# A change to a kernel

A Trainium2 kernel in raw Bass. Each change is traced through the code before it is run; then its result is given, and at the end why.

## The inputs

From the reference program:

~~~python
kernel_name = 'mk_lm_tower_d1_tok_ids512_r4_4382d6'
~~~

The reference program's inputs, by name, type and shape:

~~~text
x: int32 [2, 1024]
L0_tok_emb_weight: float32 [125, 128]
L0_tok_conv_weight: float32 [128, 1, 2]
L0_attn_w_qkv: float32 [1536, 128]
L0_attn_u_qkv: float32 [128]
L0_attn_sigma_qkv: float32 []
L0_attn_w_out: float32 [128, 512]
L0_attn_b_out: float32 [128]
L0_attn_u_out: float32 [512]
L0_attn_sigma_out: float32 []
L0_attn_temperature: float32 []
L0_ffn_controller: float32 [128, 16, 4]
L0_ffn_f1: float32 [128, 16, 4, 32]
L0_ffn_f2: float32 [16, 4, 32, 128]
~~~

## The kernel

This version passes the check below. Parts that the changes do not touch are left out, as marked.

~~~python
import numpy as np
from contextlib import ExitStack
import concourse.bass as bass
from concourse import mybir
F32 = mybir.dt.float32
F32R = mybir.dt.float32r
BF16 = mybir.dt.bfloat16
I32 = mybir.dt.int32
# ... lines 9 to 15 stand in the diff
H, DH = 8, 64
NT = SEQ // P
TILES = B * NT
# ... lines 19 to 22 left out
CW = 2 * P
HALF = SEQ // 2
GROUP = 16
ES = 64
F = 32
PAIRS = B * SEQ // (2 * GROUP)
GROUPS = 2 * PAIRS
PPT = PAIRS // TILES
NK = ES * F // P
QMAX = 127.0
ROUND = 12582912.0
NEG = -3.0e38
# ... lines 35 to 41 stand in the diff
            return ctx.enter_context(nc.sbuf_tensor(name, shape, dt))
        def sem(name):
# ... lines 44 to 49 stand in the diff
        ones = sb("ones", [P, P])
# ... lines 51 to 54 left out
        emb_sb = sb("emb_sb", [P, D])
        conv_sb = sb("conv_sb", [P, 2, D])
        quant = sb("quant", [P, 3 * D])
        table = sb("table", [P, 2, D])
        qs = sb("qs", [P, 8])
        wv_sb = sb("wv_sb", [P, H * DH])
        wo_sb = sb("wo_sb", [P, H // 2, D])
# ... lines 62 to 67 stand in the diff
        x2 = sb("x2", [P, TILES, D])
        x2t = sb("x2t", [P, B * SEQ])
        xt = sb("xt", [P, SEQ])
# ... lines 71 to 73 left out
        q_st = sb("q_st", [P, 2, SEQ], F32R)
        k_hi = sb("k_hi", [P, 2, SEQ], F32R)
        k_lo = sb("k_lo", [P, 2, SEQ], F32R)
        v_all = sb("v_all", [P, NT, H, P], F32R)
        v_slot = sb("v_slot", [P, 2, NT, P], F32R)
# ... lines 79 to 84 left out
        arena = sb("arena", [P, 8 * SEQ])
# ... lines 86 to 90 left out
        one_hot = [probs_flat[:, 2 * SEQ * b:2 * SEQ * b + SEQ + 1] for b in range(B)]
        x2_flat = x2[:, :, :].rearrange("p t d -> p (t d)")
        tok_sb = [x2_flat[:, SEQ * b:SEQ * (b + 1)].bitcast(I32) for b in range(B)]
# ... lines 94 to 104 stand in the diff
        o_pair = arena[:, 6 * SEQ:8 * SEQ].rearrange("p (s n) -> p s n", s=2)
        inter_p = arena[:, :].rearrange("p (j d) -> p j d", d=D)
        v_flat = v_all[:, :, :, :].rearrange("p t h c -> p (t h c)").bitcast(F32)
# ... lines 108 to 114 left out
        logits = arena[:, 0:SEQ]
        wait_passed = sem("wait_passed")
# ... lines 117 to 124 stand in the diff
        setup_pe = sem("setup_pe")
        setup_act = sem("setup_act")
        setup_pool = sem("setup_pool")
        one_hot_ready = sem("one_hot_ready")
        h_mm = sem("h_mm")
        h_ready = sem("h_ready")
# ... lines 131 to 137 left out
        xt_done = sem("xt_done")
# ... lines 139 to 144 stand in the diff
        work_mm = sem("work_mm")
        work_hi = sem("work_hi")
        work_read = sem("work_read")
# ... lines 148 to 183 left out
        N_CONST = 14
        def wait_apart(engine, semaphore, value):
            engine.wait_ge(semaphore, value)
            engine.sem_inc(wait_passed, 1)
# ... lines 188 to 194 stand in the diff
        LAST = {**SUM, (1, 3): "t0", (1, 5): "t1", (1, 7): "l0"}
        PAIR_WORK = [FIRST, MID, MID, SWITCH, AGAIN, MID, MID, LAST, {}]
# ... lines 197 to 207 stand in the diff
        def transposes_bank(t, a, drain):
            return 2 * (t - 1) + a if drain and t > 0 else TRANS + a
        def int_bank(c, q):
            return 4 * ((c + 1) % 2) + q
        def int_parts(c, q):
            experts = inter_t.rearrange("p j (u e) -> p e j u", u=2)
            return (experts[:, 16 * c + q:16 * c + 16:4, :, :],
# ... lines 215 to 221 stand in the diff
                self.index = p + i
                self.step0 = 2 * SPH * p + 2 * SPH * i
                self.chunk0 = 2 * CPH * p + 2 * CPH * i
                self.head_pair = p + i % 4
# ... lines 226 to 232 stand in the diff
                return self.use(*next(x for x in self.work if self.work[x] == kind))
            def high(self, k, t):
# ... lines 235 to 245 left out
        def _(pool):
# ... lines 247 to 267 left out
            pool.wait_ge(const_ready, count[0])
            const(pool.affine_select(out=quad[:, :], in_=quad[:, :], compare_op=ALU.is_ge, fill=0.0,
# ... lines 270 to 282 stand in the diff
                pool.tensor_tensor(rstd[:, tiles], rstd[:, tiles], powers[:, 0:tiles.stop - tiles.start], ALU.pow
# ... lines 284 to 286 left out
            pool.wait_ge(setup_dve, SETUP_RATIO)
            pool.tensor_tensor(norm_sb[:, 26:28], norm_sb[:, 24:26], powers[:, 2 * NT:2 * NT + 2],
                               ALU.pow).then_inc(setup_pool, 1)
            def add_bias(b):
# ... lines 291 to 298 stand in the diff
                pool.wait_ge(x2_done, 4 * j + 4)
                pool.tensor_copy(quarter(x2_hi, j), x2[:, 4 * j:4 * j + 4, :]).then_inc(x2_hi_done, 1)
# ... lines 301 to 317 left out
            def divide(pair):
                for k in range(2):
                    for t in range(SPH):
# ... lines 321 to 328 left out
                        if k == 1 and t < 2 and pair.i > 0:
# ... lines 330 to 332 left out
                            half = slice(t * HALF, (t + 1) * HALF)
                            pool.tensor_tensor(o_pair[:, 0, half], o_pair[:, 0, half], o_pair[:, 1, half],
                                               ALU.add).then_inc(o_summed, 1)
                        if (k, t) == (1, 4) and pair.i == 7:
                            pool.wait_ge(scores_ready, B * SPB - SPH)
# ... lines 338 to 343 stand in the diff
            pool.wait_ge(work_mm, Pair(7).use_of("l0"))
# ... lines 345 to 354 left out
        def _(sp):
            sp.dma_start(emb_sb[0:VOCAB, :], emb).then_inc(tables_loaded, 16)
# ... lines 357 to 363 stand in the diff
                             ).then_inc(w_loaded, 16)
            def head_part(k, which):
                rows = slice(DH * k, DH * (k + 1))
                for part in range(2):
                    half = slice(DH * part, DH * (part + 1))
                    for dst, w, low in ((q_st, 0, part), (k_hi, 1, 0), (k_lo, 1, 1)):
                        if w == which:
                            sp.dma_start(dst[half, k, :].bitcast(F32), pair_qk[rows, w, low, :]
                                         ).then_inc(qk_loaded[k], 16)
            def head_qk(k):
                head_part(k, 0)
                head_part(k, 1)
# ... lines 376 to 398 stand in the diff
                    sp.dma_start(o_pair[side, part, :], o_slot[DH * part:DH * (part + 1), k, :]
                                 ).then_inc(o_moved[k], 16)
# ... lines 401 to 415 stand in the diff
                    wait_apart(sp, work_mm, pair.use_of("k1"))
                    weights(pair.head_pair + 2)
                    wait_apart(sp, qk_split, 4 * pair.index + 4)
                    wait_apart(sp, scores_ready, pair.step0 + SPH)
# ... lines 420 to 433 left out
        def _(pe):
            def embed(c):
                b, bank = c // 2, c if c < 2 else WORK
                for t in range(4 * (c % 2), 4 * (c % 2) + 4):
                    dst = ps[:, bank, (t % 4) * P:(t % 4 + 1) * P]
                    pe.matmul(dst, one_hot[b][:, t * P:(t + 1) * P], table[:, 0, :], start=True, stop=False)
# ... lines 440 to 460 stand in the diff
                if t % 4 == 3:
# ... lines 462 to 492 stand in the diff
                own = t // 4
                for c in (1 - own, own):
                    bank = ps[:, SCORES + 2 * (t % 2) + c, :]
                    q = q_st[:, k, t * P:(t + 1) * P]
                    half = slice(c * HALF, (c + 1) * HALF)
# ... lines 498 to 502 left out
            def transposes(n, t, a, bank, begins):
# ... lines 504 to 508 left out
                for q in range(4):
                    col = (4 * a + q) * P
# ... lines 511 to 522 stand in the diff
                        ins = pe.matmul(ps[:, PV_BANK, 0:CW], v_slot[:, slot, jt, :], src[:, c_local % 2, jt, :],
                                        start=jt == 0 and src is pt_hi, stop=jt == NT - 1 and src is pt_lo)
                if quarter == 3:
                    ins.then_inc(pv_done, 1)
            def lagging(pair, k, t, drain=False):
                n = pair.step0 + k * SPH + t
                fresh = pair.i == 0 and k == 0
                tr = not (fresh and t < T_LAG) and not (drain and t >= T_LAG)
                late = t - PV_LAG - (t % 2 == 0)
                pv = not (fresh and late < 0) and not (drain and late >= 0)
# ... lines 533 to 550 stand in the diff
                    ins = pe.matmul(ps[u * ES:(u + 1) * ES, bank, :], ctrl_sb[:, :],
                                    x2_pairs[:, b * PAIRS // 2:(b + 1) * PAIRS // 2, u, :], start=True, stop=True)
                return ins
            def project_output(src, weights, c, bank):
                for j in range(4):
                    tile = 4 * c + j
                    ins = pe.matmul(ps[:, bank, j * P:(j + 1) * P], src[:, tile * P:(tile + 1) * P], weights,
                                    start=True, stop=True)
                return ins
            def work(pair, k, t):
# ... lines 561 to 578 stand in the diff
                    if kind[0] == "x":
                        pe.wait_ge(xhat_done, 2 * NT)
# ... lines 581 to 677 left out
            for i in range(TILES):
# ... lines 679 to 683 left out
                for j in range(PPT):
                    ins = pe.matmul(ps[32 * j:32 * (j + 1), i % 4, 0:D], perm[:, PPT * i + j, :],
                                    inter_p[:, PPT * i + j, :], start=True, stop=True, tile_position=(0, 32 * j))
# ... lines 687 to 718 stand in the diff
                if which == 0:
                    return act.activation(dst, ps[:, WORK, :], ACT.Copy, scale=q_scale)
                return act.activation(dst, ps[:, WORK, :], ACT.Copy)
# ... lines 722 to 744 stand in the diff
                    high_values(int(kind[1]), WORK).then_inc(work_hi, 1)
                elif kind[0] == "e":
                    tiles = slice(4 * int(kind[1]), 4 * int(kind[1]) + 4)
                    act.activation(h_sb[:, tiles, :], ps[:, WORK, :].rearrange("p (t d) -> p t d", d=D),
                                   ACT.Relu).then_inc(h_ready, 1)
# ... lines 750 to 781 left out
            def exponentials(pair, k, t):
                n = pair.step0 + k * SPH + t
                act.wait_ge(max_done, n + 1)
                if not (pair.i == 0 and k == 0 and t < 4):
                    act.wait_ge(pt_ready, 2 * n - 6)
                act.activation(probs[:, t % 4, :].rearrange("p (a c) -> p a c", a=2),
                               ps[:, SCORES + 2 * (t % 2):SCORES + 2 * (t % 2) + 2, :], ACT.Exp,
                               bias=neg_max[:, t % 4:t % 4 + 1],
                               accum_out=row_sum[:, t % 4:t % 4 + 1]).then_inc(exp_done, 1)
            def pair_steps(pair):
# ... lines 792 to 800 stand in the diff
                    act.wait_ge(taken_mm, i + 1)
                    act.activation(taken[:, :, 8 * i:8 * i + 8].rearrange("p e g -> p g e"),
                                   ps[:, TAKEN + i % 4, :].rearrange("p (g e) -> p g e", e=ES),
                                   ACT.Copy).then_inc(taken_done, 1)
# ... lines 805 to 811 stand in the diff
                               ).then_inc(x2t_done, 1)
# ... lines 813 to 828 left out
        def _(dve):
            count = [0]
            def link(ins):
                count[0] += 1
                ins.then_inc(setup_dve, 1)
                dve.wait_ge(setup_dve, count[0])
            link(dve.memset(qs[:, :], 0.0))
# ... lines 836 to 857 stand in the diff
                dve.memset(one_hot[b][:, 0:1], 0.0).then_inc(one_hot_ready, 1)
# ... lines 859 to 870 stand in the diff
                first, end = NORMS[g]
                for t in range(first, end):
                    dve.wait_ge(stat_done, TILES_BEFORE[g] + t - first + 1)
                    ins = dve.bn_aggr(mv[:, t, :], stats[:, t, :])
                ins.then_inc(setup_norm, 1)
                dve.wait_ge(setup_norm, g + 1)
                dve.tensor_scalar(rstd[:, first:end], mv[:, first:end, 1], EPS, None, ALU.add).then_inc(aggr_done, 1)
            def normalise_tile(t, dst, done):
                dve.tensor_scalar(dst, h_sb[:, t, :], mv[:, t, 0:1], rstd[:, t:t + 1],
                                  ALU.subtract, ALU.mult).then_inc(done, 1)
            for g in range(2):
                dve.wait_ge(h_ready, g + 1)
# ... lines 883 to 930 stand in the diff
            def break_ties(b, bank):
                return dve.tensor_tensor(of_batch(logit, b), ps[:, bank, :].rearrange("p (j t) -> p j t", t=GROUP),
                                         tie[:, :].unsqueeze(1).broadcast_to([P, PAIRS // 2, GROUP]), ALU.add)
            def largest(b):
                dve.tensor_reduce(of_batch(group_max, b), of_batch(logit, b), AXX, ALU.max).then_inc(choose, 1)
# ... lines 936 to 973 left out
            def work(pair, k, t):
# ... lines 975 to 977 left out
                if kind[0] == "s":
                    dve.wait_ge(work_mm, pair.use(k, t))
# ... lines 980 to 990 stand in the diff
                fresh = pair.i == 0 and k == 0
                if (fresh and t < T_LAG) or (drain and t >= T_LAG):
# ... lines 993 to 1005 left out
            def maxima(pair, k, t):
                n = pair.step0 + k * SPH + t
                dve.wait_ge(scores_ready, n + 1)
                dve.tensor_reduce(neg_max[:, t % 4:t % 4 + 1],
                                  ps[:, SCORES + 2 * (t % 2):SCORES + 2 * (t % 2) + 2, :].rearrange(
                                      "p a c -> p (a c)"), AXX, ALU.max, negate=True).then_inc(max_done, 1)
            def pair_steps(pair):
                for k in range(2):
                    for t in range(SPH):
                        maxima(pair, k, t)
# ... lines 1016 to 1021 stand in the diff
                        if pair.i == 0:
# ... lines 1023 to 1066 left out
                    dve.tensor_copy(*int_parts(c, q)).then_inc(int_right, 1)
# ... lines 1068 to 1076 stand in the diff
    import concourse.bacc as bacc
    from concourse.bass_utils import run_bass_kernel_spmd
    a = {k: np.asarray(v) for k, v in inputs.items()}
# ... lines 1080 to 1098 stand in the diff
        "b_out": a["L0_attn_b_out"].reshape(1, D),
        "controller": a["L0_ffn_controller"].reshape(D, ES),
# ... lines 1101 to 1113 left out
~~~

## The check

Each version is built for the chip and then run in the instruction-level simulator with its race detector on. The run must end, and the outputs must be finite and agree with the reference within bounds. A version can fail by a data race, a semaphore race, a deadlock, NaN or inf, wrong values, a read of memory that it has not written, or a refusal by the build. The simulator fills memory that was never written with NaN and refuses most reads of bytes that still belong to an earlier tile. The race detector takes semaphore waits and drains, with what follows from them, as order. Queue order serves between TensorE's matmuls and transposes, except in the row-tile case below; on another engine it does not order a compute instruction's write after an earlier compute instruction's read, whatever the distance. It also counts as data races, when nothing orders them, two engines on one PSUM bank and 32-partition quadrant, reads included; two matmuls from different row tiles of one tiling mode into one bank and quadrant; and two Pool instructions in which different Q7 cores both read or both write the same 16 partitions, the cores being counted from each operand's start partition. A wait on an engine's compute instruction covers its earlier compute instructions. Most reads of SBUF or PSUM bytes last written under another tensor's name are refused, padding included.

## Change 1, to the kernel above

~~~diff
--- before.py
+++ after.py
@@ -9,7 +9,6 @@
 ALU = mybir.AluOpType
 ACT = mybir.ActivationFunctionType
 AXX = mybir.AxisListType.X
-MAX_OVER_PARTITIONS = bass.bass_isa.ReduceOp.max
 P = 128
 B, SEQ, D = 2, 1024, 128
 VOCAB = 125
@@ -35,7 +34,7 @@
 EPS = 1e-5
 TIE = 1e-6 / (GROUP - 1)
 T_LAG, PV_LAG = 3, 5
-def layer_kernel(nc, tok, emb, conv, w_pairs, wv, wqkv_rows, u_qkv, wo_pairs, wo_twice, wo_rows, u_out,
+def layer_kernel(nc, tok, emb, conv, w_pairs, w_twice, wv, wqkv_rows, u_cols, wo_pairs, wo_twice, wo_rows,
                  sigma_qkv, sigma_out, temperature, b_out, controller, f1, f2, out):
     with ExitStack() as ctx:
         def sb(name, shape, dt=F32):
@@ -44,6 +43,8 @@
             return ctx.enter_context(nc.semaphore(name))
         ps = ctx.enter_context(nc.psum_tensor("ps", [P, 8, 512], F32))
         SCORES, TRANS, PV_BANK, WORK = 0, 4, 6, 7
+        top = ps[:, 3, 0:VOCAB]
+        v_ps, u2_ps, square_ps = ps[:, 3, 256:269], ps[:, 3, 272:277], ps[:, 3, 288:292]
         ident = sb("ident", [P, P])
         ident_b = sb("ident_b", [P, P], BF16)
         neg_diag = sb("neg_diag", [P, P], BF16)
@@ -62,6 +63,7 @@
         wo_last = sb("wo_last", [P, 2, D])
         sig = sb("sig", [P, 3])
         norm_sb = sb("norm_sb", [P, 32])
+        u_sb = sb("u_sb", [P, 1 + H // 2])
         w_slot = sb("w_slot", [P, 2, P])
         b_sb = sb("b_sb", [P, D])
         h_sb = sb("h_sb", [P, TILES, D])
@@ -94,11 +96,10 @@
         hidden = probs_flat[:, 0:2 * SEQ].rearrange("p (k g) -> p k g", g=GROUPS)
         result = probs_flat[:, 2 * SEQ:4 * SEQ].rearrange("p (t d) -> p t d", d=D)
         perm = x2t[:, :].rearrange("p (j t) -> p j t", t=2 * GROUP)
-        wu_sb = arena[:, 0:12 * P].rearrange("p (t d) -> p t d", d=D)
+        wt_sb = arena[:, 0:8 * P].rearrange("p (i w c) -> p i w c", w=2, c=P)
         wr_sb = arena[:, 12 * P:24 * P].rearrange("p (t d) -> p t d", d=D)
         wor_sb = arena[:, 24 * P:24 * P + H * DH]
-        wou_sb = arena[:, 28 * P:28 * P + H * DH]
-        uo_row, u_row = xt[:, 0:H * DH], xt[:, H * DH:H * DH + D]
+        twice_sb = arena[:, 28 * P:32 * P].rearrange("p (w k c) -> p w k c", w=2, k=2)
         x_hat = [arena[:, 4 * SEQ:5 * SEQ].rearrange("p (t d) -> p t d", d=D), x2[:, NT:TILES, :]]
         pair_qk = arena[:, 0:4 * SEQ].rearrange("p (w l n) -> p w l n", w=2, l=2)
         o_slot = arena[:, 4 * SEQ:6 * SEQ].rearrange("p (s n) -> p s n", s=2)
@@ -117,8 +118,11 @@
         const_ready = sem("const_ready")
         tok_loaded = [sem(f"tok_loaded{b}") for b in range(B)]
         tables_loaded = sem("tables_loaded")
-        wqkv_loaded = sem("wqkv_loaded")
-        wout_loaded = sem("wout_loaded")
+        wt_loaded = sem("wt_loaded")
+        proj_loaded = sem("proj_loaded")
+        twice_loaded = sem("twice_loaded")
+        rows_loaded = sem("rows_loaded")
+        sig_loaded = sem("sig_loaded")
         attn_loaded = sem("attn_loaded")
         ffn_loaded = sem("ffn_loaded")
         setup_dve = sem("setup_dve")
@@ -139,6 +143,9 @@
         v_mm = sem("v_mm")
         v_hi_done = sem("v_hi_done")
         v_lo_done = sem("v_lo_done")
+        first_mm = sem("first_mm")
+        first_hi = sem("first_hi")
+        first_lo = sem("first_lo")
         w_loaded = sem("w_loaded")
         qk_loaded = [sem(f"qk_loaded{i}") for i in range(2)]
         vs_loaded = [sem(f"vs_loaded{i}") for i in range(2)]
@@ -188,7 +195,8 @@
         SUM = {(1, 2): "s0", (1, 4): "s1"}
         QK = {(0, 3): "q0", (0, 5): "q1", (0, 7): "k0", (1, 1): "k1"}
         MID = {**QK, **SUM}
-        FIRST = {(0, 0): "e2", (0, 1): "e3", **QK}
+        FIRST = {(0, 0): "e2", (0, 1): "e3", (0, 4): "dk0", (0, 5): "dk1", (0, 6): "dq0", (0, 7): "dq1",
+                 (1, 1): "q0", (1, 2): "q1", (1, 3): "k0", (1, 4): "k1"}
         SWITCH = {(0, 0): "x0", (0, 1): "x1", (0, 2): "q0", (0, 3): "q1", (0, 5): "k0", (0, 7): "k1",
                   (1, 0): "v0", (1, 1): "v1", (1, 3): "v2", (1, 5): "v3", (1, 6): "v4", (1, 7): "v5", **SUM}
         AGAIN = {(0, 0): "v6", (0, 1): "v7", **MID}
@@ -197,11 +205,11 @@
         def order(work):
             return sorted(work)
         def highs(work):
-            return [x for x in order(work) if work[x][0] == "v"]
+            return [x for x in order(work) if work[x][0] in "dv"]
         def splits(work):
             return [x for x in order(work) if work[x][0] in "qk"]
-        USES = [4 + sum(len(w) for w in PAIR_WORK[:i]) for i in range(9)]
-        HIGHS = [4 + sum(len(highs(w)) for w in PAIR_WORK[:i]) for i in range(9)]
+        USES = [sum(len(w) for w in PAIR_WORK[:i]) for i in range(9)]
+        HIGHS = [sum(len(highs(w)) for w in PAIR_WORK[:i]) for i in range(9)]
         NORMS = [(0, 4), (4, 8), (8, 16), (0, 8), (8, 12), (12, 16)]
         TILES_BEFORE = [sum(b - a for a, b in NORMS[:g]) for g in range(len(NORMS))]
         LAST_OUTPUTS = [(0, 0, WORK), (0, 1, TRANS), (1, 0, TRANS + 1), (1, 1, WORK)]
@@ -215,7 +223,8 @@
                     ps[:, int_bank(c, q), :].rearrange("p (k j u) -> p k j u", k=4, u=2))
         CHOICES = (0, 1, PV_BANK, WORK)
         TAKEN = 2
-        SETUP_QK = {"k0": WORK, "k1": 0, "q0": 1, "q1": 2}
+        FIRST_HEAD = {"dk0": WORK, "dk1": TRANS, "dq0": 2, "dq1": TRANS + 1}
+        FIRST_VALUES = [PV_BANK, TRANS, TRANS + 1, PV_BANK, TRANS, TRANS + 1, PV_BANK, WORK]
         class Pair:
             def __init__(self, i, p=0):
                 self.work, self.b, self.i = PAIR_WORK[i], i // 4, i
@@ -226,7 +235,7 @@
                 self.head = 2 * p + 2 * (i % 4)
                 self.uses = len(MID) * p + USES[i]
                 self.highs = HIGHS[i]
-                self.slot_loads = 16 * p + 16 * (i + 1)
+                self.slot_loads = 16 * p + 16 * i
             def use(self, k, t):
                 return self.uses + order(self.work).index((k, t)) + 1
             def use_of(self, kind):
@@ -270,13 +279,6 @@
                                      base=31, pattern=[[32, 4]], channel_multiplier=-1))
             const(pool.tensor_scalar(tie[:, :], tie[:, :], TIE, 1.0, ALU.mult, ALU.mult))
             assert count[0] == N_CONST
-            pool.wait_ge(setup_dve, 3)
-            pool.partition_all_reduce(qs[:, 1:2], qs[:, 0:1], P, MAX_OVER_PARTITIONS).then_inc(setup_pool, 1)
-            pool.wait_ge(wqkv_loaded, 32)
-            pool.tensor_tensor(wu_sb, wr_sb, u_row.unsqueeze(1).broadcast_to([P, 12, D]), ALU.mult
-                               ).then_inc(setup_pool, 1)
-            pool.wait_ge(wout_loaded, 16 * 5)
-            pool.tensor_tensor(wou_sb, wor_sb, uo_row, ALU.mult).then_inc(setup_pool, 1)
             def deviations(g):
                 tiles = slice(*NORMS[g])
                 pool.wait_ge(aggr_done, g + 1)
@@ -291,8 +293,6 @@
                 pool.wait_ge(xhat_done, NT * (b + 1))
                 pool.tensor_tensor(h_sb[:, b * NT:(b + 1) * NT, :], h_sb[:, b * NT:(b + 1) * NT, :],
                                    b_sb[:, :].unsqueeze(1).broadcast_to([P, NT, D]), ALU.add).then_inc(bias_added, 1)
-            pool.wait_ge(attn_loaded, 64)
-            add_bias(0)
             def quarter(parts, j):
                 return parts[j // 2][:, 4 * (j % 2):4 * (j % 2) + 4, :]
             def token_high(j):
@@ -338,6 +338,9 @@
                             token_high(0)
                         if (k, t) == (1, 5) and pair.i == 7:
                             token_high(1)
+                        if (k, t) == (1, 5) and pair.i == 0:
+                            pool.wait_ge(attn_loaded, 32)
+                            add_bias(0)
                         if (k, t) == (1, 7) and pair.i == 0:
                             add_bias(1)
             run_pairs(pool, divide)
@@ -357,7 +360,7 @@
             sp.dma_start(conv_sb[0:VOCAB, :, :].rearrange("p k d -> p (k d)"),
                          conv.rearrange("(o k) d -> o (k d)", o=1).partition_broadcast(VOCAB)
                          ).then_inc(tables_loaded, 16)
-            for b in range(B):
+            def tokens(b):
                 sp.dma_start(tok_sb[b], tok[b:b + 1, :].partition_broadcast(P)).then_inc(tok_loaded[b], 16)
             def weights(index):
                 sp.dma_start(w_slot[:, :, :].rearrange("p w c -> p (w c)"), w_pairs[index, :, :]
@@ -376,23 +379,20 @@
             def head_v(h, k):
                 sp.dma_start(v_slot[:, k, :, :].bitcast(F32), v_all[:, :, h, :].bitcast(F32)
                              ).then_inc(vs_loaded[k], 16)
-            sp.dma_start(uo_row, u_out.partition_broadcast(P)).then_inc(wout_loaded, 16)
-            sp.dma_start(wor_sb, wo_rows).then_inc(wout_loaded, 16)
-            weights(0)
-            sp.dma_start(wv_sb[:, :], wv).then_inc(attn_loaded, 16)
+            tokens(0)
+            sp.dma_start(u_sb[:, :], u_cols).then_inc(wt_loaded, 16)
+            sp.dma_start(wt_sb.rearrange("p i w c -> p i (w c)"), w_pairs[0:H // 2].rearrange("i d c -> d i c")
+                         ).then_inc(wt_loaded, 16)
+            sp.dma_start(wv_sb[:, :], wv).then_inc(proj_loaded, 16)
+            sp.dma_start(wo_sb[:, :, :], wo_pairs).then_inc(proj_loaded, 16)
+            sp.dma_start(twice_sb.rearrange("p w k c -> p (w k c)"), w_twice).then_inc(twice_loaded, 16)
+            tokens(1)
+            weights(1)
             sp.dma_start(b_sb[:, :], b_out.partition_broadcast(P)).then_inc(attn_loaded, 16)
-            sp.dma_start(wo_sb[:, :, :], wo_pairs).then_inc(attn_loaded, 16)
             sp.dma_start(wo_last[:, :, :], wo_twice).then_inc(attn_loaded, 16)
             sp.dma_start(ctrl_sb[:, :], controller).then_inc(ffn_loaded, 16)
             sp.dma_start(f1_sb[:, :], f1).then_inc(ffn_loaded, 16)
             sp.dma_start(f2_sb[:, :, :], f2).then_inc(ffn_loaded, 16)
-            sp.wait_ge(work_read, 2)
-            head_part(0, 1)
-            sp.wait_ge(work_read, 4)
-            head_part(0, 0)
-            weights(1)
-            sp.wait_ge(v_lo_done, NT)
-            head_v(0, 0)
             def move_output(k):
                 side = slice(DH * k, DH * (k + 1))
                 for part in range(2):
@@ -401,15 +401,14 @@
             def pair_loads(pair):
                 if pair.i > 0:
                     wait_apart(sp, scores_ready, pair.step0)
-                head_qk(1)
+                    head_qk(1)
                 if pair.i == 4:
                     wait_apart(sp, work_read, pair.use_of("v7"))
                     wait_apart(sp, pv_done, pair.chunk0 - CPH)
                     head_v(0, 0)
                 if pair.i > 0:
                     wait_apart(sp, pv_done, pair.chunk0)
-                head_v(pair.head + 1, 1)
-                if pair.i > 0:
+                    head_v(pair.head + 1, 1)
                     wait_apart(sp, o_done, pair.chunk0)
                     move_output(1)
                 if pair.i < 7:
@@ -440,21 +439,31 @@
                     ins = pe.matmul(dst, one_hot[b][:, 1 + t * P:1 + (t + 1) * P], table[:, 1, :],
                                     start=False, stop=True)
                 return ins
+            pe.wait_ge(const_ready, N_CONST)
+            pe.wait_ge(setup_dve, SETUP_DIAG)
+            pe.matmul(top, ones[0:VOCAB, :], quant[0:VOCAB, 0:VOCAB], start=True, stop=True).then_inc(setup_pe, 1)
+            pe.wait_ge(wt_loaded, 32)
+            for t in range(12):
+                if t == 8:
+                    pe.wait_ge(proj_loaded, 32)
+                rows = wt_sb[:, t % 4, t // 4, :] if t < 8 else wv_sb[:, (t - 8) * P:(t - 7) * P]
+                pe.matmul(v_ps[:, t:t + 1], rows, u_sb[:, 0:1], start=True, stop=True)
+            for j in range(H // 2):
+                last = pe.matmul(v_ps[:, 12:13], wo_sb[:, j, :], u_sb[:, 1 + j:2 + j], start=j == 0,
+                                 stop=j == H // 2 - 1)
+            last.then_inc(setup_pe, 1)
             pe.wait_ge(setup_dve, SETUP_TABLES)
             pe.wait_ge(one_hot_ready, 2)
             embed(0).then_inc(h_mm, 1)
             embed(1).then_inc(h_mm, 1)
-            pe.wait_ge(setup_dve, SETUP_VECTORS)
+            pe.wait_ge(rows_loaded, 32)
+            pe.wait_ge(setup_act, 2)
             for t in range(12):
-                last = pe.matmul(ps[:, 6, 0:1], wr_sb[:, t, :], norm_sb[:, t:t + 1],
-                                 start=t == 0, stop=t == 11)
-            last.then_inc(setup_pe, 1)
+                pe.matmul(u2_ps[:, 0:1], wr_sb[:, t, :], norm_sb[:, t:t + 1], start=t == 0, stop=t == 11)
             for t in range(4):
-                last = pe.matmul(ps[:, 7, t:t + 1], wor_sb[:, t * P:(t + 1) * P], norm_sb[:, 12:13],
+                last = pe.matmul(u2_ps[:, 1 + t:2 + t], wor_sb[:, t * P:(t + 1) * P], norm_sb[:, 12:13],
                                  start=True, stop=True)
             last.then_inc(setup_pe, 1)
-            pe.wait_ge(setup_act, 3)
-            pe.wait_ge(const_ready, N_CONST)
             for t in range(NT):
                 pe.wait_ge(xhat_done, t + 1)
                 ins = pe.transpose(ps[:, 5 + t // 4, (t % 4) * P:(t % 4 + 1) * P], x_hat[0][:, t, :], ident[:, :])
@@ -462,31 +471,38 @@
                     ins.then_inc(xt_mm, 1)
             def project_values(t, bank):
                 return pe.matmul(ps[:, bank, :], xt[:, t * P:(t + 1) * P], wv_sb[:, :], start=True, stop=True)
-            def project_qk(kind, bank=WORK):
+            def project_qk(kind):
                 which, c = "qk".index(kind[0]), int(kind[1])
-                return pe.matmul(ps[:, bank, :], w_slot[:, which, :], xt[:, c * HALF:(c + 1) * HALF],
+                return pe.matmul(ps[:, WORK, :], w_slot[:, which, :], xt[:, c * HALF:(c + 1) * HALF],
                                  start=True, stop=True)
-            pe.wait_ge(h_ready, 2)
-            pe.wait_ge(w_loaded, 16)
-            for kind in SETUP_QK:
-                pe.wait_ge(xt_done, int(kind[1]) + 1)
-                project_qk(kind, SETUP_QK[kind]).then_inc(work_mm, 1)
-                if kind == "k0":
+            def project_twice(kind, k, bank):
+                which, c = "qk".index(kind[1]), int(kind[2])
+                return pe.matmul(ps[:, bank, :], twice_sb[:, which, k, :], xt[:, c * HALF:(c + 1) * HALF], start=True, stop=True)
+            pe.wait_ge(twice_loaded, 16)
+            for kind, bank in FIRST_HEAD.items():
+                pe.wait_ge(xt_done, int(kind[2]) + 1)
+                project_twice(kind, 0, bank).then_inc(first_mm, 1)
+                if kind == "dk0":
                     pe.wait_ge(setup_dve, SETUP_SQUARES)
-                    pe.matmul(ps[:, 4, 0:4], ones[:, :], norm_sb[:, 18:22], start=True, stop=True
+                    pe.matmul(square_ps, ones[:, :], norm_sb[:, 18:22], start=True, stop=True
                               ).then_inc(setup_pe, 1)
-            pe.wait_ge(attn_loaded, 64)
-            pe.wait_ge(setup_dve, SETUP_RATIO)
-            for t in range(NT):
-                if t == 3:
-                    pe.wait_ge(work_read, 1)
-                if t >= 4:
-                    pe.wait_ge(v_lo_done, t - 3)
-                project_values(t, 4 + t % 4).then_inc(v_mm, 1)
-            pe.wait_ge(work_read, 4)
+            def first_values(t):
+                for i in (2 * t, 2 * t + 1):
+                    if i == 2:
+                        pe.wait_ge(first_lo, 4)
+                    if i >= 3:
+                        pe.wait_ge(v_lo_done, 2 * min(i - 2, 4))
+                    if i == 7:
+                        pe.wait_ge(work_read, 2)
+                    project_values(i, FIRST_VALUES[i]).then_inc(v_mm, 1)
             def scores(pair, k, t):
                 n = pair.step0 + k * SPH + t
-                if t == 0:
+                if pair.i == 0:
+                    if k == 0 and t == 0:
+                        pe.wait_ge(first_lo, 3)
+                    if k == 1 and t in (0, 4):
+                        pe.wait_ge(work_read, pair.use_of("dq1" if t else "dq0"))
+                elif t == 0:
                     pe.wait_ge(qk_loaded[k], 6 * pair.slot_loads)
                 if not (pair.i == 0 and k == 0 and t < 2):
                     pe.wait_ge(exp_done, n - 1)
@@ -511,12 +527,14 @@
                     ins = pe.transpose(ps[:, bank, q * P:(q + 1) * P],
                                        probs[:, (t - T_LAG) % 4, col:col + P], ident[:, :])
                 ins.then_inc(pt_ready, 1)
-            def values(chunk, c_local, slot, slot_loads, quarter, begins):
+            def values(chunk, c_local, slot, slot_loads, quarter, begins, direct):
                 if quarter == 0:
                     pe.wait_ge(lo_done, 4 * chunk + 4)
                     if not begins:
                         pe.wait_ge(o_done, chunk)
-                    if c_local == 0:
+                    if begins:
+                        pe.wait_ge(v_lo_done, 2 * NT)
+                    if c_local == 0 and not direct:
                         pe.wait_ge(vs_loaded[slot], slot_loads)
                 for jt in (2 * quarter, 2 * quarter + 1):
                     for src in (pt_hi, pt_lo):
@@ -533,18 +551,19 @@
                 c_local = late // 2 % CPH
                 chunk = pair.chunk0 + k * CPH + late // 2
                 slot = k if late >= 0 else 1 - k
-                loads = pair.slot_loads - (16 if k == 0 and late < 0 else 0)
                 if fresh and t == T_LAG:
-                    pe.wait_ge(v_lo_done, NT)
+                    pe.wait_ge(v_lo_done, 12)
                 for half in range(2):
                     if tr:
                         transposes(n, t, half, transposes_bank(t, half, drain),
                                    (fresh and t == T_LAG) or (drain and t > 0))
+                if fresh and t < 4:
+                    first_values(t)
                 work(pair, k, t)
                 for half in range(2):
                     if pv:
-                        values(chunk, c_local, slot, loads, half + (2 if t % 2 == 0 else 0),
-                               fresh and t == PV_LAG)
+                        values(chunk, c_local, slot, pair.slot_loads, half + (2 if t % 2 == 0 else 0),
+                               fresh and t == PV_LAG, pair.i == 0 and (k, late) >= (0, 0))
             def expert_logits(b, bank):
                 x2_pairs = x2t[:, :].rearrange("p (j u t) -> p j u t", u=2, t=GROUP)
                 for u in range(2):
@@ -561,18 +580,20 @@
                 kind = pair.work.get((k, t))
                 if not kind:
                     return
-                pe.wait_ge(work_read, pair.use(k, t) - 1)
+                if kind != "e2":
+                    pe.wait_ge(work_read, pair.use(k, t) - 1)
                 if kind == "q0":
-                    pe.wait_ge(w_loaded, 16 * (pair.index + 2))
+                    pe.wait_ge(w_loaded, 16 * (pair.index + 1))
                 if kind in ("q0", "q1") and pair.i == 3:
                     pe.wait_ge(xt_done, 2 + int(kind[1]) + 1)
                 if kind[0] in "qk":
                     ins = project_qk(kind)
+                elif kind[0] == "d":
+                    ins = project_twice(kind, 1, WORK)
                 elif kind[0] == "v":
                     ins = project_values(int(kind[1]), WORK)
                 elif kind[0] == "e":
                     pe.wait_ge(one_hot_ready, 2 * B)
-                    pe.wait_ge(v_lo_done, NT)
                     ins = embed(int(kind[1]))
                 elif kind[0] in "xt":
                     c = int(kind[1])
@@ -687,32 +708,32 @@
                 ins.then_inc(res_mm, 1)
         @block.scalar
         def _(act):
-            act.dma_start(u_row, u_qkv.partition_broadcast(P)).then_inc(wqkv_loaded, 16)
-            act.dma_start(wr_sb, wqkv_rows).then_inc(wqkv_loaded, 16)
             for i, x in enumerate((sigma_qkv, sigma_out, temperature)):
-                act.dma_start(sig[:, i:i + 1], x.partition_broadcast(P)).then_inc(wout_loaded, 16)
+                act.dma_start(sig[:, i:i + 1], x.partition_broadcast(P)).then_inc(sig_loaded, 16)
+            act.wait_ge(tok_loaded[0], 16)
+            act.dma_start(wr_sb, wqkv_rows).then_inc(rows_loaded, 16)
+            act.dma_start(wor_sb, wo_rows).then_inc(rows_loaded, 16)
             def embedded(c):
                 act.wait_ge(h_mm, c + 1)
                 act.activation(h_sb[:, 4 * c:4 * c + 4, :], ps[:, c, :].rearrange("p (t d) -> p t d", d=D),
                                ACT.Relu).then_inc(h_ready, 1)
-            act.wait_ge(wout_loaded, 16 * 5)
+            act.wait_ge(sig_loaded, 48)
             act.activation(norm_sb[:, 28:29], sig[:, 2:3], ACT.Exp).then_inc(setup_act, 1)
+            act.wait_ge(setup_pe, 2)
+            act.activation(norm_sb[:, 0:13], v_ps, ACT.Copy).then_inc(setup_act, 1)
             embedded(0)
             embedded(1)
-            act.wait_ge(setup_pe, 1)
-            act.activation(norm_sb[:, 13:14], ps[:, 6, 0:1], ACT.Copy).then_inc(setup_act, 1)
-            act.wait_ge(setup_pe, 2)
-            act.activation(norm_sb[:, 14:18], ps[:, 7, 0:4], ACT.Copy).then_inc(setup_act, 1)
+            act.wait_ge(setup_pe, 3)
+            act.activation(norm_sb[:, 13:18], u2_ps, ACT.Copy).then_inc(setup_act, 1)
             for c in range(2):
                 act.wait_ge(xt_mm, c + 1)
                 act.activation(xt[:, c * HALF:(c + 1) * HALF], ps[:, 5 + c, :], ACT.Copy).then_inc(xt_done, 1)
             q_scale, v_scale = norm_sb[:, 31:32], norm_sb[:, 29:30]
-            def high_qk(kind, bank):
-                which, c = "qk".index(kind[0]), int(kind[1])
-                dst = pair_qk[:, which, 0, c * HALF:(c + 1) * HALF].bitcast(F32R)
-                if which == 0:
-                    return act.activation(dst, ps[:, bank, :], ACT.Copy, scale=q_scale)
-                return act.activation(dst, ps[:, bank, :], ACT.Copy)
+            def high_twice(kind, k, bank):
+                half = slice(int(kind[2]) * HALF, (int(kind[2]) + 1) * HALF)
+                if kind[1] == "q":
+                    return act.activation(q_st[:, k, half], ps[:, bank, :], ACT.Copy, scale=q_scale)
+                return act.activation(k_hi[:, k, half], ps[:, bank, :], ACT.Copy)
             def whole_qk(kind):
                 which, c = "qk".index(kind[0]), int(kind[1])
                 dst = pair_qk[:, which, 1, c * HALF:(c + 1) * HALF]
@@ -722,23 +743,30 @@
             def high_values(t, bank):
                 return act.activation(v_all[:, t, :, 0:DH], ps[:, bank, :].rearrange("p (h c) -> p h c", c=DH),
                                       ACT.Copy, scale=v_scale)
-            for j, kind in enumerate(SETUP_QK):
-                act.wait_ge(work_mm, j + 1)
-                if kind == "q0":
+            for j, (kind, bank) in enumerate(FIRST_HEAD.items()):
+                act.wait_ge(first_mm, j + 1)
+                if kind == "dq0":
                     act.wait_ge(setup_dve, SETUP_SCALES)
-                high_qk(kind, SETUP_QK[kind]).then_inc(work_hi, 1)
-            for t in range(NT):
-                act.wait_ge(v_mm, t + 1)
-                high_values(t, 4 + t % 4).then_inc(v_hi_done, 1)
+                high_twice(kind, 0, bank).then_inc(first_hi, 1)
+            def first_values(t):
+                for i in (2 * t, 2 * t + 1):
+                    act.wait_ge(v_mm, i + 1)
+                    bank = ps[:, FIRST_VALUES[i], :].rearrange("p (h c) -> p h c", c=DH)
+                    act.activation(v_slot[:, 0:2, i, 0:DH], bank[:, 0:2, :], ACT.Copy, scale=v_scale
+                                   ).then_inc(v_hi_done, 1)
+                    act.activation(v_all[:, i, 2:H, 0:DH], bank[:, 2:H, :], ACT.Copy, scale=v_scale
+                                   ).then_inc(v_hi_done, 1)
             def work(pair, k, t):
                 kind = pair.work.get((k, t))
                 if not kind or kind[0] in "sl":
                     return
                 act.wait_ge(work_mm, pair.use(k, t))
                 if kind[0] in "qk":
-                    if kind == "q0":
+                    if kind == "q0" and pair.i > 0:
                         act.wait_ge(qk_loaded[1], 6 * pair.slot_loads)
                     whole_qk(kind).then_inc(work_read, 1)
+                elif kind[0] == "d":
+                    high_twice(kind, 1, WORK).then_inc(work_hi, 1)
                 elif kind[0] == "v":
                     if kind == "v0":
                         act.wait_ge(vs_loaded[1], pair.slot_loads)
@@ -792,9 +820,14 @@
                 for k in range(2):
                     for t in range(SPH):
                         lagging(pair, k, t)
+                        first = pair.i == 0 and k == 0 and t < 4
+                        if first:
+                            first_values(t)
+                            exponentials(pair, k, t)
                         work(pair, k, t)
                         output(pair, k, t)
-                        exponentials(pair, k, t)
+                        if not first:
+                            exponentials(pair, k, t)
             run_pairs(act, pair_steps)
             def take(tiles):
                 for i in tiles:
@@ -805,7 +838,7 @@
             for t in range(PV_LAG):
                 lagging(Pair(8), 0, t, drain=True)
                 output(Pair(8), 0, t, drain=True)
-            act.wait_ge(vs_loaded[1], 16 * 8)
+            act.wait_ge(vs_loaded[1], 16 * 7)
             for c in range(2):
                 act.wait_ge(x2t_mm, c + 1)
                 act.activation(x2t[:, (2 + c) * HALF:(3 + c) * HALF], ps[:, TRANS + c, :], ACT.Copy
@@ -836,22 +869,21 @@
             link(dve.memset(table[:, :, :], 0.0))
             dve.wait_ge(tables_loaded, 32)
             link(dve.tensor_reduce(qs[0:VOCAB, 0:1], emb_sb[0:VOCAB, :], AXX, ALU.max, apply_absolute_value=True))
-            link(dve.tensor_reduce(qs[0:VOCAB, 2:3], conv_sb[0:VOCAB, :, :].rearrange("p k d -> p (k d)"), AXX,
-                                   ALU.max, apply_absolute_value=True))
-            dve.wait_ge(setup_pool, 1)
-            link(dve.tensor_scalar(qs[0:VOCAB, 3:5], qs[0:VOCAB, 1:3], 1.0 / QMAX, None, ALU.mult))
-            link(dve.reciprocal(qs[0:VOCAB, 5:7], qs[0:VOCAB, 3:5]))
-            parts = [(emb_sb[0:VOCAB, :], quant[0:VOCAB, 0:D], 0),
-                     (conv_sb[0:VOCAB, :, :].rearrange("p k d -> p (k d)"), quant[0:VOCAB, D:3 * D], 1)]
-            for w, q, i in parts:
+            dve.wait_ge(const_ready, N_CONST)
+            link(dve.tensor_scalar(quant[0:VOCAB, 0:VOCAB], ident[0:VOCAB, 0:VOCAB], qs[0:VOCAB, 0:1], None, ALU.mult))
+            assert count[0] == SETUP_DIAG
+            def scale(i):
+                link(dve.tensor_scalar(qs[0:VOCAB, 3 + i:4 + i], qs[0:VOCAB, 1 + i:2 + i], 1.0 / QMAX, None, ALU.mult))
+                link(dve.reciprocal(qs[0:VOCAB, 5 + i:6 + i], qs[0:VOCAB, 3 + i:4 + i]))
+            def quantise(w, q, i):
                 link(dve.tensor_scalar(q, w, qs[0:VOCAB, 5 + i:6 + i], ROUND, ALU.mult, ALU.add))
                 link(dve.tensor_scalar(q, q, ROUND, qs[0:VOCAB, 3 + i:4 + i], ALU.subtract, ALU.mult))
                 link(dve.tensor_tensor(q, q, w, ALU.subtract))
                 link(dve.tensor_tensor(q, w, q, ALU.add))
-            for k in range(2):
-                link(dve.tensor_tensor(table[0:VOCAB, k, :], quant[0:VOCAB, 0:D],
-                                       quant[0:VOCAB, D * (k + 1):D * (k + 2)], ALU.mult))
-            assert count[0] == SETUP_TABLES
+            conv_flat = conv_sb[0:VOCAB, :, :].rearrange("p k d -> p (k d)")
+            link(dve.tensor_reduce(qs[0:VOCAB, 2:3], conv_flat, AXX, ALU.max, apply_absolute_value=True))
+            scale(1)
+            quantise(conv_flat, quant[0:VOCAB, D:3 * D], 1)
             def rows_of(b):
                 dve.wait_ge(tok_loaded[b], 16)
                 dve.wait_ge(const_ready, N_CONST)
@@ -859,12 +891,14 @@
                 dve.tensor_scalar(one_hot[b][:, 1:SEQ + 1], tok_sb[b], float(VOCAB - 1), vocab_id[:, :],
                                   ALU.min, ALU.is_equal).then_inc(one_hot_ready, 1)
             rows_of(0)
-            dve.wait_ge(setup_pool, 2)
-            link(dve.tensor_reduce(norm_sb[:, 0:12], wu_sb, AXX, ALU.add))
-            dve.wait_ge(setup_pool, 3)
-            link(dve.tensor_reduce(norm_sb[:, 12:13], wou_sb, AXX, ALU.add))
-            assert count[0] == SETUP_VECTORS
-            rows_of(1)
+            dve.wait_ge(setup_pe, 1)
+            link(dve.tensor_reduce(qs[0:VOCAB, 1:2], top[0:VOCAB, :], AXX, ALU.max))
+            scale(0)
+            quantise(emb_sb[0:VOCAB, :], quant[0:VOCAB, 0:D], 0)
+            for k in range(2):
+                link(dve.tensor_tensor(table[0:VOCAB, k, :], quant[0:VOCAB, 0:D],
+                                       quant[0:VOCAB, D * (k + 1):D * (k + 2)], ALU.mult))
+            assert count[0] == SETUP_TABLES
             def tile_statistics(t):
                 dve.bn_stats(stats[:, t, :], h_sb[:, t, :]).then_inc(stat_done, 1)
             def variances(g):
@@ -883,48 +917,61 @@
                 for t in range(*NORMS[g]):
                     tile_statistics(t)
                 variances(g)
+            sq = norm_sb[:, 22:24]
+            scratch = quant[:, 0:12]
+            def squares(a, n, col):
+                v = norm_sb[:, a:a + n]
+                link(dve.tensor_tensor(scratch[:, 0:n], v, v, ALU.mult))
+                link(dve.tensor_reduce(norm_sb[:, col:col + 1], scratch[:, 0:n], AXX, ALU.add))
+            dve.wait_ge(setup_act, 2)
+            squares(0, 12, 18)
+            squares(12, 1, 19)
             for g in range(2):
                 dve.wait_ge(rstd_done, g + 1)
                 for t in range(*NORMS[g]):
                     normalise_tile(t, x_hat[0][:, t, :], xhat_done)
             dve.wait_ge(setup_act, 3)
-            sq = norm_sb[:, 22:24]
-            scratch = quant[:, 0:12]
-            for a, n, col in ((0, 12, 18), (12, 1, 19), (13, 1, 20), (14, 4, 21)):
-                v = norm_sb[:, a:a + n]
-                link(dve.tensor_tensor(scratch[:, 0:n], v, v, ALU.mult))
-                link(dve.tensor_reduce(norm_sb[:, col:col + 1], scratch[:, 0:n], AXX, ALU.add))
+            squares(13, 1, 20)
+            squares(14, 4, 21)
             assert count[0] == SETUP_SQUARES
-            dve.wait_ge(setup_pe, 3)
-            link(dve.reciprocal(sq, ps[:, 4, 2:4]))
-            link(dve.tensor_tensor(norm_sb[:, 24:26], ps[:, 4, 0:2], sq, ALU.mult))
+            dve.wait_ge(setup_pe, 4)
+            link(dve.reciprocal(sq, square_ps[:, 2:4]))
+            link(dve.tensor_tensor(norm_sb[:, 24:26], square_ps[:, 0:2], sq, ALU.mult))
             assert count[0] == SETUP_RATIO
-            dve.wait_ge(setup_pool, 4)
-            dve.wait_ge(wout_loaded, 16 * 5)
-            dve.wait_ge(setup_act, 3)
+            dve.wait_ge(setup_pool, 1)
+            dve.wait_ge(sig_loaded, 48)
             link(dve.tensor_tensor(norm_sb[:, 29:31], norm_sb[:, 26:28], sig[:, 0:2], ALU.mult))
             link(dve.scalar_tensor_tensor(norm_sb[:, 31:32], norm_sb[:, 29:30], norm_sb[:, 28:29],
                                           norm_sb[:, 29:30], ALU.mult, ALU.mult))
             assert count[0] == SETUP_SCALES
             q_scale, v_scale, o_scale = norm_sb[:, 31:32], norm_sb[:, 29:30], norm_sb[:, 30:31]
             dve.wait_ge(const_ready, N_CONST)
-            def low_qk(kind, bank):
-                which, c = "qk".index(kind[0]), int(kind[1])
-                high = pair_qk[:, which, 0, c * HALF:(c + 1) * HALF]
-                dst = pair_qk[:, which, 1, c * HALF:(c + 1) * HALF].bitcast(F32R)
-                if which == 0:
-                    return dve.scalar_tensor_tensor(dst, ps[:, bank, :], q_scale, high, ALU.mult, ALU.subtract)
-                return dve.tensor_tensor(dst, ps[:, bank, :], high, ALU.subtract)
+            def low_twice(kind, k, bank):
+                half = slice(int(kind[2]) * HALF, (int(kind[2]) + 1) * HALF)
+                if kind[1] == "q":
+                    low = q_st[DH:P, k, half]
+                    return dve.scalar_tensor_tensor(low, ps[DH:P, bank, :], q_scale[DH:P, :], low.bitcast(F32),
+                                                    ALU.mult, ALU.subtract)
+                return dve.tensor_tensor(k_lo[:, k, half], ps[:, bank, :], k_hi[:, k, half].bitcast(F32), ALU.subtract)
             def low_values(t, bank):
                 return dve.scalar_tensor_tensor(
                     v_all[:, t, :, DH:P], ps[:, bank, :].rearrange("p (h c) -> p h c", c=DH), v_scale,
                     v_all[:, t, :, 0:DH].bitcast(F32), ALU.mult, ALU.subtract)
-            for j, kind in enumerate(SETUP_QK):
-                dve.wait_ge(work_hi, j + 1)
-                low_qk(kind, SETUP_QK[kind]).then_inc(work_read, 1)
-            for t in range(NT):
-                dve.wait_ge(v_hi_done, t + 1)
-                low_values(t, 4 + t % 4).then_inc(v_lo_done, 1)
+            for j, (kind, bank) in enumerate(FIRST_HEAD.items()):
+                dve.wait_ge(first_hi, j + 1)
+                low_twice(kind, 0, bank).then_inc(first_lo, 1)
+            rows_of(1)
+            def first_values(t):
+                for i in (2 * t, 2 * t + 1):
+                    bank = ps[:, FIRST_VALUES[i], :].rearrange("p (h c) -> p h c", c=DH)
+                    dve.wait_ge(v_hi_done, 2 * i + 1)
+                    dve.scalar_tensor_tensor(v_slot[:, 0:2, i, DH:P], bank[:, 0:2, :], v_scale,
+                                             v_slot[:, 0:2, i, 0:DH].bitcast(F32), ALU.mult, ALU.subtract
+                                             ).then_inc(v_lo_done, 1)
+                    dve.wait_ge(v_hi_done, 2 * i + 2)
+                    dve.scalar_tensor_tensor(v_all[:, i, 2:H, DH:P], bank[:, 2:H, :], v_scale,
+                                             v_all[:, i, 2:H, 0:DH].bitcast(F32), ALU.mult, ALU.subtract
+                                             ).then_inc(v_lo_done, 1)
             def of_batch(a, b):
                 return a[:, b * PAIRS // 2:(b + 1) * PAIRS // 2]
             logit = logits.rearrange("p (j t) -> p j t", t=GROUP)
@@ -980,11 +1027,14 @@
                     add_output((pair.i - 1) // 4 * NT + 4 * int(kind[1]), WORK)
                     return
                 if kind == "l0":
-                    dve.wait_ge(qk_loaded[1], 6 * 16 * 8)
+                    dve.wait_ge(qk_loaded[1], 6 * 16 * 7)
                     dve.wait_ge(work_mm, pair.use(k, t))
                     break_ties(0, WORK).then_inc(work_read, 1)
                     return
                 dve.wait_ge(work_hi, pair.high(k, t))
+                if kind[0] == "d":
+                    low_twice(kind, 1, WORK).then_inc(work_read, 1)
+                    return
                 low_values(int(kind[1]), WORK).then_inc(work_read, 1)
             def lagging(pair, k, t, drain=False):
                 n = pair.step0 + k * SPH + t
@@ -1016,6 +1066,8 @@
                         if not (pair.i == 0 and k == 0 and t == 0):
                             reciprocals(pair, k, t)
                         lagging(pair, k, t)
+                        if pair.i == 0 and k == 0 and t < 4:
+                            first_values(t)
                         work(pair, k, t)
                         if (k, t) == (1, 7) and pair.i in (0, 4):
                             dve.wait_ge(bias_added, 1 + pair.i // 4)
@@ -1068,9 +1120,9 @@
             for i in range(TILES):
                 dve.wait_ge(res_mm, i + 1)
                 dve.tensor_tensor(result[:, i, :], ps[:, i % 4, 0:D], h_sb[:, i, :], ALU.add).then_inc(result_done, 1)
-SETUP_TABLES = 16
-SETUP_VECTORS = SETUP_TABLES + 2
-SETUP_SQUARES = SETUP_VECTORS + 8
+SETUP_DIAG = 4
+SETUP_TABLES = 20
+SETUP_SQUARES = SETUP_TABLES + 8
 SETUP_RATIO = SETUP_SQUARES + 2
 SETUP_SCALES = SETUP_RATIO + 2
 def kernel(**inputs):
@@ -1080,19 +1132,20 @@
     w = a["L0_attn_w_qkv"]
     wo = a["L0_attn_w_out"]
     pairs = w[:2 * H * DH].reshape(2, H // 2, P, D).transpose(1, 3, 0, 2).reshape(H // 2, D, 2 * P)
+    first = w[:2 * H * DH].reshape(2, H, DH, D)[:, :2]
     wo_t = wo.reshape(D, H, DH).transpose(2, 1, 0)
     arrays = {
         "tok": a["x"].astype(np.int32, copy=False),
         "emb": a["L0_tok_emb_weight"],
         "conv": a["L0_tok_conv_weight"].reshape(D, 2).T,
         "w_pairs": np.concatenate([pairs, pairs[:2]], axis=0),
+        "w_twice": np.stack([first, first], axis=2).transpose(4, 0, 1, 2, 3).reshape(D, 4 * P),
         "wv": w[2 * H * DH:].T,
         "wqkv_rows": w.reshape(12, P, D).transpose(1, 0, 2),
-        "u_qkv": a["L0_attn_u_qkv"].reshape(1, D),
+        "u_cols": np.concatenate([a["L0_attn_u_qkv"].reshape(1, D), a["L0_attn_u_out"].reshape(H // 2, P)]).T,
         "wo_pairs": wo_t.reshape(DH, H // 2, 2, D).transpose(2, 0, 1, 3).reshape(P, H // 2, D),
         "wo_twice": np.concatenate([wo_t[:, H - 2:], wo_t[:, H - 2:]], axis=0),
         "wo_rows": wo,
-        "u_out": a["L0_attn_u_out"].reshape(1, H * DH),
         "sigma_qkv": a["L0_attn_sigma_qkv"].reshape(1, 1),
         "sigma_out": a["L0_attn_sigma_out"].reshape(1, 1),
         "temperature": a["L0_attn_temperature"].reshape(1, 1),
~~~

### Trace

**1. Inventory of the hunks, in diff order.**
- The `partition_all_reduce` constant goes. The signature gains `w_twice` and `u_cols`, and loses `u_qkv` and `u_out`.
- PSUM views are added: `top = ps[:, 3, 0:VOCAB]`, and `v_ps`, `u2_ps`, `square_ps`, all in bank 3. SBUF gains `u_sb`.
- Arena views: `wt_sb` (0 to 8P) and `twice_sb` (28P to 32P) replace `wu_sb` and `wou_sb`.
- New semaphores: `wt_loaded`, `proj_loaded`, `twice_loaded`, `rows_loaded`, `sig_loaded`, `first_mm`, `first_hi`, `first_lo`.
- `FIRST` gains `dk0..dq1` at (0,4) to (0,7) and moves q/k to (1,1) to (1,4). `USES` and `HIGHS` start at 0. `FIRST_HEAD`, `FIRST_VALUES` and `slot_loads` change.
- Pool: the reduce and the two products go; `add_bias(0)` moves to (1,5).
- SP: new load order; `head_qk(1)` and `head_v(...,1)` run only for pair.i > 0.
- PE: the top matmul, the v matmuls, the u2 matmuls, `project_twice`, `first_values`, and changed waits in scores, values and work.
- ACT and DVE: matching reads of the banks, and reordered setup.
- Constants: `SETUP_DIAG` 4, `SETUP_TABLES` 20. Host: new arrays.

**2. Arena views.** Do the new views overlap? `wt_sb` ends at 8P, `wr_sb` is 12P to 24P, `wor_sb` 24P to 28P, `twice_sb` 28P to 32P, and `x_hat[0]` starts at 4*SEQ = 32P. They are disjoint. `whole_qk("k1")` writes `pair_qk` w=1, l=1, second half, which is 28P to 32P. It waits `work_mm` for its own matmul at (1,4), behind `dq1` at (0,7) on PE, so the last read of `twice_sb` is covered.

**3. Setup counts on DVE.** From `SETUP_DIAG` = 4: conv reduce 1, `scale(1)` 2, `quantise` 4 gives 11; the top reduce 1, `scale(0)` 2, `quantise` 4 gives 18; two table products give 20 = `SETUP_TABLES`. Four `squares` calls of two links give +8. These agree with the constants. `setup_pe` goes top 1, v 2, u2 3, squares 4, and the readers wait 1, 2, 3, 4. `setup_pool` now has only the ratio's pow, and DVE waits 1.

**4. Bank 3 in setup.** Four views share one 2 KiB bank: columns 0 to 124, 256 to 268, 272 to 276, 288 to 291. The columns are disjoint, so the question is whether PE writes one view while another engine reads another.

PE in order: `pe.matmul(top, ones[0:VOCAB, :], quant[0:VOCAB, 0:VOCAB], ...).then_inc(setup_pe, 1)`, then `pe.wait_ge(wt_loaded, 32)`, then twelve `pe.matmul(v_ps[:, t:t + 1], ...)` with `pe.wait_ge(proj_loaded, 32)` at t == 8, then four into `v_ps[:, 12:13]`, with the increment to 2.

The DVE reader: `rows_of(0)`, then `dve.wait_ge(setup_pe, 1)`, then `tensor_reduce(qs[0:VOCAB, 1:2], top[0:VOCAB, :], AXX, ALU.max)`. It reads bank 3 on partitions 0 to 124, hence all four quadrants.

What orders that read before the v matmuls? PE's waits between them are `wt_loaded` and `proj_loaded`, raised by SP's DMAs of `u_sb`, `wt_sb`, `wv_sb` and `wo_sb`. SP issues these after `tokens(0)`, with no printed wait on DVE's reduce. The first PE wait that follows the read is `pe.wait_ge(setup_dve, SETUP_TABLES)`, after the last v matmul.

What orders the read after them? The read waits for `setup_pe` 1 only, which the top matmul raises before the v matmuls begin. Nothing orders it in that direction either.

The Trainium skill's PSUM page states that TensorE writing and VectorE reading one bank × quadrant collide even at disjoint columns. So the v matmuls and the reduce of `top` are an unordered pair on bank 3, on every schedule.

**5. ACT on the same bank.** `act.wait_ge(setup_pe, 2)` then `act.activation(norm_sb[:, 0:13], v_ps, ACT.Copy)` reads bank 3. DVE's reduce of `top` waits only for 1 and is not ordered with this copy. That is a second pair, read against read. The u2 matmuls do wait for `setup_act` 2 and, behind `SETUP_TABLES`, for the reduce, so those are closed.

**6. Squares and scores on bank 3.** The square matmul waits `SETUP_SQUARES`, which follows `dve.wait_ge(setup_act, 3)`, so ACT's copy of `u2_ps` is over. Scores at odd t use bank 3; the first waits `first_lo` 3, which DVE raises after the ratio's reads of `square_ps`. Closed.

**7. First value tiles.** `FIRST_VALUES` = 6, 4, 5, 6, 4, 5, 6, 7. Tile 2 into bank 5 waits `first_lo` 4, which covers dq1. Tile 3 waits `v_lo_done` 2, which covers tile 0 in bank 6; tile 4 waits 4 for tile 1; tile 5 waits 6 for tile 2; tile 6 waits 8, for tile 3. The transposes at t = 3 wait 12, which covers tiles 0 to 5. Tile 7 in WORK waits `work_read` 2, after e2 and e3.

**8. What follows tile 7 in WORK.** At (0,4) `dk0` writes bank 7 after `pe.wait_ge(work_read, pair.use(k, t) - 1)`, that is 3 − 1 = 2, already met before tile 7. DVE's low parts of tile 7 are counted in `v_lo_done`, whose 16 PE first awaits in `values` at t = 5. `scores` waits `exp_done` n − 1; scores(4) gives exponentials up to t = 2, before ACT's `first_values(3)`. The place of `scores` in PE's loop and the waits in `transposes` are left out, so this is a probable second PSUM conflict and not needed for the verdict.

**9. Operand legality.** The new one-column matmuls have K of 128 or 125 from partition 0, with fp32 output inside one bank. `low_twice` takes `ps[DH:P]`, `q_scale[DH:P]` and `q_st[DH:P]`, all starting at partition 64, with one PSUM tensor input. `top` is written by the matmul before its read. No refusal by the build shows in the printed lines.

**10. Weighing.** The fault expected first is the one in step 4: `v_ps` shares bank 3 with `top`, and PE goes on to it without any wait on DVE's reduce. It holds on every schedule and comes early in setup. Step 5 repeats it between ACT and DVE, and step 8 would come later. The forecast is a data race by PSUM bank conflict.

Verdict before the run: it fails with a data race (chance of passing: 4 in 100).

### Result

The version failed with a data race.

~~~text
PsumBankConflict: PSUM bank conflict (core 0): DVE READ(ps) and the earlier PE WRITE(ps) both use PSUM bank 3, partitions 0-31, and nothing orders them: the earlier instruction is PE instruction #9 and engine DVE is only synchronized with PE instructions through #1.
Prior Instruction I-1036 :  PE Matmult out=[dt.float32@ps_set+1799:[[4096, 128], [1, 1]]] in=[dt.float32@u_sb_set:[[5, 128], [1, 1]], dt.float32@arena_set+896:[[8192, 128], [1, 128]]] start_tensor_calc=True stop_tensor_calc=True tile_size=(128, 128) tile_position=(0, 0) 
Current Instruction I-6200 : DVE TensorReduce wait:S[setup_pe]>=1 out=[dt.float32@qs_set+1:[[8, 125], [1, 1]]] in=[dt.float32@ps_set+1536:[[4096, 125], [1, 125]]] op=AluOpType.max axis=AxisListType.X  update:S[setup_dve]++1
~~~

## Trying a fix

Step 4 found this: DVE's reduce of `top`, released by `setup_pe` 1, meets PE's later column writes from `wt_sb` through `u_sb` in bank 3. A home for `top` in bank 2 also closes step 5. Step 8's tile 7 needs a wait before pair 0's `dk0`.

~~~diff
--- before.py
+++ after.py
@@ -44,5 +44,5 @@
         ps = ctx.enter_context(nc.psum_tensor("ps", [P, 8, 512], F32))
         SCORES, TRANS, PV_BANK, WORK = 0, 4, 6, 7
-        top = ps[:, 3, 0:VOCAB]
+        top = ps[:, 2, 0:VOCAB]
         v_ps, u2_ps, square_ps = ps[:, 3, 256:269], ps[:, 3, 272:277], ps[:, 3, 288:292]
         ident = sb("ident", [P, P])
@@ -581,4 +581,6 @@
                 if not kind:
                     return
+                if kind == "dk0":
+                    pe.wait_ge(v_lo_done, 2 * NT)
                 if kind != "e2":
                     pe.wait_ge(work_read, pair.use(k, t) - 1)
~~~

Bank 2 is next written by `dq0`, behind PE's wait for `SETUP_TABLES`, which covers the reduce. Bank 3 then passes from `v_ps` to `u2_ps` behind `setup_act` 2. The added wait asks for 16, all that `first_values` raises, from work that needs PE only through t = 3 in the printed lines, so a deadlock is unlikely. The larger risk is a further fault in left-out lines or later reordered loads that the early stop hid. Chance of passing: 66 in 100.

The patched version failed with a data race.

~~~text
PsumBankConflict: PSUM bank conflict (core 0): DVE READ(ps) and the earlier Activation READ(ps) both use PSUM bank 6, partitions 0-31, and nothing orders them: the earlier instruction is Activation instruction #18 and engine DVE is only synchronized with Activation instructions through #17. Two engines may not access one 2048-byte PSUM bank within the same 32-partition quadrant at the same time, reads included and whether or not their bytes overlap (here partitions 0-127 on Activation and 0-127 on DVE): the bank is one single-ported RAM per partition and the hardware does not arbitrate. On trn2 the NEFF runs to completion and NRT reports TRAINIUM_NC_ERROR_TYPE_PSUM_COLLISION (NRT_EXEC_COMPLETED_WITH_ERR, code 1004), a colliding read can return corrupted data and a colliding Activation or DVE write is mostly dropped; measured for every pairing of a PE write, an Activation read or write and a DVE read or write in one block, clean across quadrants and across banks. Order the two with a semaphore wait, or put them on different banks. (neuron-cc's scheduler fences such pairs, in a pass co
~~~

### A second try, on top of the first

The conflict in bank 3 is gone; another one, which the early stop hid, now shows in bank 6. ACT's `first_values` reads each bank twice, heads 0 and 1 into `v_slot`, then heads 2 to `H` into `v_all`. Its queue holds five DMAs, eleven activations up to the last `high_twice`, then tile 0's copies as #17 and #18. DVE waits `2 * i + 1` on `v_hi_done`, which covers #17 only, and reads `FIRST_VALUES[0]`, bank 6, while #18 may still read it. Disjoint columns do not help. The change set this off by splitting one copy into two with an increment between. DVE has to wait for both copies before its first read, hence `2 * i + 2`; the second wait is then redundant. The one loop serves all eight tiles, and `low_twice` follows a single copy per bank.

~~~diff
--- before.py
+++ after.py
@@ -967,9 +967,8 @@
                 for i in (2 * t, 2 * t + 1):
                     bank = ps[:, FIRST_VALUES[i], :].rearrange("p (h c) -> p h c", c=DH)
-                    dve.wait_ge(v_hi_done, 2 * i + 1)
+                    dve.wait_ge(v_hi_done, 2 * i + 2)
                     dve.scalar_tensor_tensor(v_slot[:, 0:2, i, DH:P], bank[:, 0:2, :], v_scale,
                                              v_slot[:, 0:2, i, 0:DH].bitcast(F32), ALU.mult, ALU.subtract
                                              ).then_inc(v_lo_done, 1)
-                    dve.wait_ge(v_hi_done, 2 * i + 2)
                     dve.scalar_tensor_tensor(v_all[:, i, 2:H, DH:P], bank[:, 2:H, :], v_scale,
                                              v_all[:, i, 2:H, 0:DH].bitcast(F32), ALU.mult, ALU.subtract
~~~

Both ACT copies of a tile now end before DVE's first read of its bank, and PE reuses a bank only after an even `v_lo_done` count, which covers both low parts. ACT's second copy never waits on DVE's low parts of the same tile, so the later wait adds no cycle. What remains is a fault in the left-out lines or in the first pair's new loads, which no run has yet reached. Chance of passing: 72 in 100.

The patched version passed the check.

The run confirms that the bank 6 conflict is gone and that later code passes; the patched version was not run on a chip. The two patches together cure both reported faults. It gives up the overlap of DVE's first low part with ACT's second copy of the same tile. The wait before `dk0` answered step 8's doubt, which rested partly on left-out lines, and no run tested it alone, so its need is not proven.

## Why change 1 failed

The rule for both conflicts is on the PSUM page of the Trainium skill: two engines may not use one bank × quadrant at once, disjoint columns and pairs of reads included.

Before the change, setup had no `top` in PSUM. PE's two vector results went to banks 6 and 7, and each value tile had one ACT copy, for which DVE waited.

A chip would be harmed where the accesses overlap: `PSUM_COLLISION`, and readers mostly get wrong data.

The trace in hindsight. Step 4 decided the first failure, with the right pair, bank and cause.

Step 9 is false in "one-column matmuls have K of 128 or 125": every new one-column matmul has K = 128; K = 125 belongs to `top`, which has 125 columns.

Step 7 is incomplete: it followed PE's reuse of the banks but missed that DVE, after `2 * i + 1`, reads the bank of ACT's second `first_values` copy. The second run reported that pair.

Step 5's ACT–DVE pair is real by the code, though no message named it; the patched version lacks it, as `top` left bank 3. Step 8's doubt rested partly on left-out lines and no message settles it; the patched version orders the pair with `pe.wait_ge(v_lo_done, 2 * NT)`.

To carry over. When small setup results are packed into disjoint columns of one PSUM bank, check that each access to one result is ordered against every other engine's access to the others, reads included, because the conflict goes by bank and 32-partition quadrant. When one engine's read of a bank is split into two instructions, check that another engine's access to that bank and quadrant is ordered against both.
